# A change to a kernel

A Trainium2 kernel in raw Bass. Each change is traced through the code before it is run; then its result is given, and at the end why.

## The inputs

From the reference program:

~~~python
kernel_name = 'mk_seq_preln_d2_jaxref_r8_10a7f3'
~~~

The reference program's inputs, by name, type and shape:

~~~text
L0_attn_x: float32 [4, 512, 256]
L0_attn_Wq: float32 [256, 256]
L0_attn_Wk: float32 [256, 256]
L0_attn_Wv: float32 [256, 256]
L0_attn_Wo: float32 [256, 256]
L0_ffn_W_up: float32 [1024, 256]
L0_ffn_W_gate: float32 [1024, 256]
L0_ffn_W_down: float32 [256, 1024]
L1_attn_w_qkv: float32 [768, 256]
L1_attn_b_qkv: float32 [768]
L1_attn_w_out: float32 [256, 256]
L1_attn_b_out: float32 [256]
L1_ffn_gate_w: float32 [16, 256]
L1_ffn_gate_b: float32 [16]
L1_ffn_w1_shared: float32 [256, 176]
L1_ffn_w2_shared: float32 [176, 256]
L1_ffn_w3_shared: float32 [256, 176]
L1_ffn_w1_routed: float32 [16, 256, 176]
L1_ffn_w2_routed: float32 [16, 176, 256]
L1_ffn_w3_routed: float32 [16, 256, 176]
~~~

## The kernel

This version passes the check below. Parts that the changes do not touch are left out, as marked.

~~~python
from contextlib import ExitStack
import concourse.bass as bass
from concourse import mybir
ALU = mybir.AluOpType
ACT = mybir.ActivationFunctionType
F32 = mybir.dt.float32
F32R = mybir.dt.float32r
BF16 = mybir.dt.bfloat16
X = mybir.AxisListType.X
P = 128
D = 256
KH = D // P
B, T = 4, 512
TJ = T // P
NTOK = B * T
NH, HD = 16, 16
# ... lines 17 to 20 left out
FM = FF // P
NE, EH = 16, 176
HID = NE * EH
TOP_K = 4
PAIR = 2 * P
NPAIRS = 1 + HID // PAIR
GROUP = 16
NEG = -1.0e30
# ... lines 29 to 37 stand in the diff
ROUTER_PARTS = 7
ROUTER_PAIR = 1
LN0_AGGR = 4
LAG = 2
T_BANK, PO_BANK = 6, 7
LOGIT_BANK = PO_BANK
TURN_AT = ((0, 0), (1, 1), (2, 1), (3, 1))
def attention_order():
    order = []
    for s in range(-1, NP + LAG + 1):
# ... lines 48 to 52 left out
        for u in range(TJ):
            for place in range(3):
                for kind, p, at in turns:
                    if at == (u, place) and (kind == "turn_out" or 0 <= p < NP):
# ... lines 57 to 82 left out
def load_expert_step(sp, wstage, u, slot, w1, w3, w2, done):
    ats = [w1[:, bass.ts(u, PAIR)], w3[:, bass.ts(u, PAIR)], w2[bass.ts(u, PAIR), :]]
    for k in range(3):
        sp.dma_start(wstage[:, slot, k], ats[k].rearrange("(c p) n -> p c n", p=P)).then_inc(done, 16)
def layers(nc, x, wqkv0, wo0, w_up, w_gate, w_down, wqkv1, bqk1, bv1, wo1, bo1, gate_w, gate_b,
           w1, w3, w2, x3_d, routing_d, stage, below, absout, xt4, big, wstage, kept):
    with ExitStack() as ctx:
        def sb(name, shape, dt=F32):
            return ctx.enter_context(nc.sbuf_tensor(name, shape, dt))
        def sem(name):
            return ctx.enter_context(nc.semaphore(name))
        ps = ctx.enter_context(nc.psum_tensor("ps", [P, 8, 512], F32))
        wq0 = sb("wq0", [P, 2, KH, 3 * D], F32R)
        wo0s = sb("wo0s", [P, 2, KH, D], F32R)
        wq1 = sb("wq1", [P, 2, KH, 3 * D], F32R)
        wo1s = sb("wo1s", [P, 2, KH, D], F32R)
        gws = sb("gws", [P, 2, KH, NE], F32R)
        tup = sb("tup", [P, KH, FF], F32R)
        tgate = sb("tgate", [P, KH, FF], F32R)
# ... lines 102 to 110 left out
        bv = sb("bv", [P, 2])
        bo = sb("bo", [P, D])
        gb = sb("gb", [P, NE])
        ident = sb("ident", [P, P])
# ... lines 115 to 122 left out
        xt = sb("xt", [P, 2, KH, T], F32R)
        xt0 = sb("xt0", [P, 2, KH, T], F32R)
# ... lines 125 to 155 left out
        ptr = big[:, 4096:8192].rearrange("p (l m t) -> p l m t", l=2, m=TJ)
        q1 = qv[:, 0:2 * T].rearrange("p (a t) -> p a t", a=2)
        q2 = qv[:, 2 * T:4 * T].rearrange("p (a t) -> p a t", a=2)
        v1 = qv[:, :].rearrange("p (l j n) -> p l j n", l=2, j=TJ)
        gated = pt[:, 0]
        hid = pt[:, 1]
        p1 = pt[:, 0:2].rearrange("p a h t -> p (a h) t")
        def by_tokens(bank):
            return ps[:, bank].rearrange("p (k t) -> p k t", k=KH)
# ... lines 165 to 184 left out
        xt_psum = sem("xt_psum")
        xt_hi = sem("xt_hi")
        xt_lo = sem("xt_lo")
# ... lines 188 to 208 left out
        h_hi = sem("h_hi")
        h_lo = sem("h_lo")
        down_psum = sem("down_psum")
        x2_ready = sem("x2_ready")
        qk1_psum = sem("qk1_psum")
        qk1_hi = sem("qk1_hi")
        qk1_lo = sem("qk1_lo")
# ... lines 216 to 221 stand in the diff
        exp1_done = sem("exp1_done")
        ri1_done = sem("ri1_done")
        p1_ready = sem("p1_ready")
        pt1_psum = sem("pt1_psum")
        pt1_hi = sem("pt1_hi")
        pt1_lo = sem("pt1_lo")
        out1_psum = sem("out1_psum")
# ... lines 229 to 239 left out
        N_ROUTE = 8 + 2 * TJ
# ... lines 241 to 250 left out
        def _(sp):
            def load_weights(n):
                sp.dma_start(staged(n), loads[n].rearrange("(c p) n -> p c n", p=P)).then_inc(
                    w_loaded[n % 2], 16)
            sp.dma_start(xin[:], x[0:T, :].rearrange("(j p) n -> p j n", p=P)).then_inc(x_loaded, 16)
            load_weights(0)
            load_weights(1)
            sp.dma_start(bqk[:], bqk1).then_inc(bias_loaded, 16)
            sp.dma_start(bv[:], bv1).then_inc(bias_loaded, 16)
            sp.dma_start(bo[:], bo1.to_broadcast([P, D])).then_inc(bias_loaded, 16)
            sp.dma_start(gb[:], gate_b.to_broadcast([P, NE])).then_inc(bias_loaded, 16)
            sp.wait_ge(qkv0_split, 2)
            load_weights(2)
            for n in range(3, len(loads)):
                sp.wait_ge(split_end, n - 2)
                load_weights(n)
            def batch(b, more):
                x3_rows = x3_d[bass.ts(b, T), :].rearrange("(j p) n -> p j n", p=P)
                if more:
                    x_rows = x[bass.ts(b + 1, T), :].rearrange("(j p) n -> p j n", p=P)
                    sp.wait_ge(x1_ready, b * TJ + TJ)
                    sp.dma_start(xin[:], x_rows).then_inc(x_loaded, 16)
                sp.wait_ge(x3_ready, b * TJ + TJ)
                sp.dma_start(x3_rows, xres[:]).then_inc(x3_stored, 16)
# ... lines 275 to 281 stand in the diff
            sp.wait_ge(x3_stored, 16 * B)
        @block.gpsimd
        def _(pool):
            def rstd_of(count, k):
                for g in range(2):
                    tiles = slice(2 * g, 2 * g + 2)
                    pool.wait_ge(aggr_done[k], TJ * count - 2 + 2 * g)
                    pool.tensor_tensor(vareps[:, k, tiles], mv[:, k, tiles, 1], epsc[:, tiles], ALU.add)\
# ... lines 290 to 293 left out
            pool.memset(ident[:], 0.0).then_inc(const_zero, 1)
# ... lines 295 to 300 left out
            for m in (ident, identb):
# ... lines 302 to 318 left out
            def prepare_weights():
                parts = {1: wo0s, 2: wq1, 3: wo1s, 4: gws}
                for n, w in parts.items():
# ... lines 322 to 324 left out
                    pool.tensor_tensor(w[:, 1], staged(n), w[:, 0].bitcast(F32), ALU.subtract).then_inc(split_end, 1)
                for k in range(3):
                    pool.wait_ge(abs_summed, k + 1)
                    pool.partition_all_reduce(abstot[:, k:k + 1], abssum[:, k:k + 1], P,
                                              bass.bass_isa.ReduceOp.add).then_inc(scale_step, 1)
                    pool.wait_ge(scale_step, 4 * k + 1)
                    pool.tensor_scalar(tscale[:, k:k + 1], abstot[:, k:k + 1], 1.0 / (FF * D), TEPS,
                                       ALU.mult, ALU.add).then_inc(scale_step, 1)
                    pool.wait_ge(scale_step, 4 * k + 2)
                    pool.tensor_scalar(thalf[:, k:k + 1], tscale[:, k:k + 1], 0.5, 0.0,
                                       ALU.mult, ALU.add).then_inc(scale_step, 1)
                    pool.tensor_scalar(tnhalf[:, k:k + 1], tscale[:, k:k + 1], -0.5, 0.0,
                                       ALU.mult, ALU.add).then_inc(scale_step, 1)
# ... lines 338 to 347 left out
            def rest(b, more):
                rstd_of(b * 3 + 1, 1)
                for m in range(FM):
                    pool.wait_ge(hid_done, b * FM + m + 1)
                    pool.wait_ge(h_hi, b * FM + m + 1)
                    pool.tensor_tensor(hs[:, 1, m], hid[:, m % 2], hs[:, 0, m].bitcast(F32), ALU.subtract)\
                        .then_inc(h_lo, 1)
                    if m == LN0_AGGR and more:
                        rstd_of(b + 2, 0)
                rstd_of(b * 3 + 2, 1)
                pool.wait_ge(xn_ready[1], b * 12 + 2 * TJ)
# ... lines 359 to 365 stand in the diff
            pads()
            prepare_weights()
            pool.wait_ge(bias_loaded, 64)
            with pool.Fori(0, B - 1) as b:
                rest(b, True)
            rest(B - 1, False)
        @block.vector
        def _(dve):
# ... lines 374 to 380 left out
            def normalised(count, k, src):
                for j in range(TJ):
                    if j % 2 == 0:
                        dve.wait_ge(rstd_done[k], 2 * count - 1 + j // 2)
                    dve.tensor_scalar(xn[:, j], src[:, j], mv[:, k, j, 0:1], rstd[:, k, j:j + 1],
                                      ALU.subtract, ALU.mult).then_inc(xn_ready[k], 1)
            def tile_statistics(b, n, j, ready):
                dve.wait_ge(ready, b * TJ + j + 1)
# ... lines 389 to 403 stand in the diff
                dve.tensor_tensor(xt[:, 1, :, at], by_tokens(XT_BANK[t] + g), xt[:, 0, :, at].bitcast(F32),
                                  ALU.subtract).then_inc(xt_lo, 1)
            def low_halves0(b):
                for g in range(2):
                    at = slice(HALF * g, HALF * (g + 1))
                    dve.wait_ge(xt0_hi, b * 2 + g + 1)
                    dve.tensor_tensor(xt0[:, 1, :, at], by_tokens(XT0_BANK + g),
                                      xt0[:, 0, :, at].bitcast(F32), ALU.subtract).then_inc(xt0_lo, 1)
            def low_heads(b, j):
                dve.wait_ge(qk_hi, b * 8 + 2 * j + 2)
                bank = ps[:, 2 * (j % 2)].rearrange("p (h c) -> p h c", h=2 * NH)
                dve.tensor_tensor(qkt[:, j, 0:NH, Q_LO:Q_LO + HD], bank[:, 0:NH],
                                  qkt[:, j, 0:NH, 0:HD].bitcast(F32), ALU.subtract).then_inc(qk_lo, 1)
                dve.tensor_tensor(qkt[:, j, NH:2 * NH, K_LO:K_LO + HD], bank[:, NH:2 * NH],
                                  qkt[:, j, NH:2 * NH, 0:HD].bitcast(F32), ALU.subtract).then_inc(qk_lo, 1)
            def attention(b, first):
                for event in ORDER:
                    kind, p, u = event
                    if kind == "turn_k":
# ... lines 423 to 426 left out
                        if event == NORM3_AT and not first:
                            low_norm3(b - 1)
                    elif kind == "score":
# ... lines 430 to 434 left out
                        if u == TJ - 1:
# ... lines 436 to 439 left out
                            dve.tensor_tensor(qkt[:, :, 2 * p:2 * p + 2, AUX + 1], negm[:, p % 2],
                                              aux.bitcast(F32), ALU.subtract).then_inc(m_ready, 1)
                        if first and (p, u) in TERNARY_AT:
# ... lines 443 to 445 left out
                            dve.scalar_tensor_tensor(w[:, :, :].rearrange("p c n -> p (c n)"), stage[:, (UP + k) % 2],
                                                     thalf[:, k:k + 1], below[:, k % 2], ALU.is_gt, ALU.subtract)\
                                .then_inc(split_end, 1)
                        if not first and p >= ROUTER_PAIR and TJ * (p - ROUTER_PAIR) + u < ROUTER_PARTS:
# ... lines 450 to 460 left out
                    if event == Z_AT:
                        low_half(b, XT_Z, 0)
                low_half(b, XT_Z, 1)
                if not first:
                    dve.wait_ge(x3_stored, b * 16)
                for j in range(TJ):
                    dve.wait_ge(attn_psum, b * TJ + j + 1)
                    dve.tensor_tensor(xres[:, j], ps[:, WO_BANK[j], 0:D], xin[:, j], ALU.add).then_inc(x1_ready, 1)
                    if j:
                        tile_statistics(b, 1, j - 1, x1_ready)
            def feed_forward(b, more):
# ... lines 472 to 486 left out
                for j in range(TJ):
                    dve.wait_ge(down_psum, b * TJ + j + 1)
                    if j == 0:
                        dve.wait_ge(ternary, 1)
                    dve.scalar_tensor_tensor(xres[:, j], ps[:, 4 + j, 0:D], tsgd[:, 0:1], xres[:, j],
                                             ALU.mult, ALU.add).then_inc(x2_ready, 1)
                    if j:
                        tile_statistics(b, 2, j - 1, x2_ready)
            def second_attention(b):
                for m in range(4):
# ... lines 497 to 506 stand in the diff
                    dve.wait_ge(nm1_part, b * TJ + j + 1)
                    dve.tensor_scalar(nm1s[:, j:j + 1], nm1[:, j:j + 1], 1.0 / 16, None, ALU.mult)\
                        .then_inc(nm1_ready, 1)
                def normalise(j):
                    dve.wait_ge(exp1_done, b * TJ + j + 1)
                    dve.reciprocal(ri1[:, j:j + 1], rs1[:, j:j + 1]).then_inc(ri1_done, 1)
                    dve.wait_ge(ri1_done, b * TJ + j + 1)
                    dve.tensor_scalar(p1[:, j], p1[:, j], ri1[:, j:j + 1], None, ALU.mult).then_inc(p1_ready, 1)
                for j in range(TJ):
# ... lines 516 to 528 stand in the diff
                        dve.wait_ge(bias_added, b + 1)
                    dve.tensor_tensor(xres[:, j], ps[:, 4 + j, 0:D], xres[:, j], ALU.add).then_inc(x3_ready, 1)
                    if j:
                        tile_statistics(b, 3, j - 1, x3_ready)
            def low_norm3(b):
                for g in range(2):
                    low_tokens(b, XT_LN3, g)
            def router(b, part):
                at = b * N_ROUTE
                s = score[:, :, 0:NE]
                if part == 0:
                    dve.wait_ge(elog_done, b + 1)
                    dve.tensor_scalar(prob[:], elog[:], 1.0, None, ALU.add).then_inc(route, 1)
                    dve.wait_ge(route, at + 1)
                    dve.reciprocal(elog[:], prob[:]).then_inc(route, 1)
                elif part == 1:
                    dve.wait_ge(route, at + 2)
                    dve.tensor_tensor(s, elog[:], gb[:].rearrange("p (a e) -> p a e", a=1).to_broadcast(
                        [P, TJ, NE]), ALU.add).then_inc(route, 1)
                elif part == 2:
                    dve.wait_ge(route, at + 3)
# ... lines 550 to 552 left out
                elif part == 3:
                    dve.wait_ge(route, at + 3 + TJ)
                    dve.tensor_reduce(topsum[:], top8[:, :, 0:TOP_K], X, ALU.add).then_inc(route, 1)
                    dve.tensor_copy(top4[:, :, 0:TOP_K], top8[:, :, 0:TOP_K]).then_inc(route, 1)
                elif part == 4:
                    dve.wait_ge(route, at + 5 + TJ)
# ... lines 559 to 561 left out
                elif part == 5:
                    dve.wait_ge(route, at + 6 + 2 * TJ)
                    dve.tensor_tensor(prob[:], others[:, :, 0:NE], s, ALU.not_equal).then_inc(route, 1)
                    dve.wait_ge(route, at + 7 + 2 * TJ)
                    dve.tensor_tensor(prob[:], prob[:], s, ALU.mult).then_inc(route, 1)
                else:
                    dve.wait_ge(route, at + 8 + 2 * TJ)
                    dve.tensor_tensor(probs[:], prob[:], topinv[:].rearrange(
                        "p (j a) -> p j a", a=1).to_broadcast([P, TJ, NE]), ALU.mult).then_inc(probs_ready, 1)
            def rest(b, more):
                tile_statistics(b, 1, TJ - 1, x1_ready)
                normalised(b * 3 + 1, 1, xres)
                for g in range(2):
                    low_tokens(b, XT_LN1, g)
# ... lines 576 to 580 left out
                for g in range(2):
                    low_tokens(b, XT_LN2, g)
# ... lines 583 to 599 left out
            dve.tensor_tensor(wq0[:, 1], staged(0), wq0[:, 0].bitcast(F32), ALU.subtract).then_inc(qkv0_split, 1)
            low_halves0(0)
            for j in range(TJ):
                low_heads(0, j)
            attention(0, True)
            dve.wait_ge(bias_loaded, 64)
            with dve.Fori(0, B - 1) as b:
                rest(b, True)
                attention(b + 1, False)
            rest(B - 1, False)
            for part in range(ROUTER_PARTS):
# ... lines 611 to 623 stand in the diff
                act.activation(xt[:, 0, :, at], by_tokens(XT_BANK[t] + g), ACT.Copy).then_inc(xt_hi, 1)
            def high_halves0(b):
                for g in range(2):
                    at = slice(HALF * g, HALF * (g + 1))
                    act.wait_ge(xt0_psum, b * 2 + g + 1)
                    act.activation(xt0[:, 0, :, at], by_tokens(XT0_BANK + g), ACT.Copy).then_inc(xt0_hi, 1)
            def high_heads(b):
                for j in range(TJ):
                    act.wait_ge(qkv_psum, b * TJ + j + 1)
                    bank = ps[:, 2 * (j % 2)].rearrange("p (h a c) -> p h a c", h=2 * NH, a=1)
                    act.activation(qkt[:, j, 0:NH, 0:AUX].rearrange("p h (a c) -> p h a c", c=HD)[:, :, 0:3:2],
                                   bank[:, 0:NH].to_broadcast([P, NH, 2, HD]), ACT.Copy).then_inc(qk_hi, 1)
                    act.activation(qkt[:, j, NH:2 * NH, 0:AUX].rearrange("p h (a c) -> p h a c", c=HD)[:, :, 0:2],
                                   bank[:, NH:2 * NH].to_broadcast([P, NH, 2, HD]), ACT.Copy).then_inc(qk_hi, 1)
                    act.activation(vh[:, j, :, 0:HD], ps[:, 2 * (j % 2) + 1, 0:D].rearrange("p (h c) -> p h c", h=NH),
                                   ACT.Copy).then_inc(v_ready, 1)
            def keep_routing(b):
                rows = routing_d[:, bass.ts(b, T)].rearrange("(e g) n -> e g n", e=NE)
                act.wait_ge(probt_psum, b + 1)
                act.activation(probt[:], ps[0:NE, T_BANK], ACT.Copy).then_inc(probt_ready, 1)
# ... lines 644 to 646 left out
            def attention(b, first):
                for event in ORDER:
                    kind, p, u = event
                    if kind in ("turn_k", "turn_q", "turn_shifted_q"):
# ... lines 651 to 664 left out
                        act.activation(to, ps[0:rows, T_BANK], ACT.Copy).then_inc(turn_read, 1)
                        if event == NORM3_AT and not first:
# ... lines 667 to 676 left out
                    elif kind == "copy_out":
# ... lines 678 to 680 left out
                        act.activation(ot[:, p % 2], ps[:, PO_BANK], ACT.Copy).then_inc(out_copied, 1)
                    if first and event in ABS_AT:
# ... lines 683 to 686 left out
                    if event == LOGITS_AT and not first:
                        keep_norm3(b - 1)
                    if event == Z_AT:
                        if not first:
                            act.wait_ge(kept, b * 32 - 16)
                        high_half(b, XT_Z, 0)
                high_half(b, XT_Z, 1)
                if not first:
                    keep_routing(b - 1)
            def feed_forward(b):
                def high(m):
                    act.wait_ge(hid_done, b * FM + m + 1)
                    act.activation(hs[:, 0, m], hid[:, m % 2], ACT.Copy).then_inc(h_hi, 1)
# ... lines 700 to 702 left out
                    if m >= 2:
                        act.wait_ge(hid_done, b * FM + m - 1)
                    act.activation(gated[:, r], ps[:, 2 * r], ACT.Silu, scale=tscale[:, 0:1]).then_inc(silu_done, 1)
                    if m:
                        high(m - 1)
                high(FM - 1)
            def second_attention(b):
# ... lines 710 to 727 stand in the diff
                feed_forward(b)
                if more:
                    high_halves0(b + 1)
                for g in range(2):
                    high_tokens(b, XT_LN2, g)
                second_attention(b)
                if more:
# ... lines 735 to 738 left out
            def high_norm3(b):
                for g in range(2):
                    high_tokens(b, XT_LN3, g)
            def keep_norm3(b):
                act.wait_ge(xt_lo, b * 2 * NXT + 2 * NXT)
                act.dma_start(xt4[:, bass.ts(b, 2 * KH)].bitcast(F32), xt[:].rearrange("p l k t -> p (l k) t").bitcast(F32))\
# ... lines 745 to 749 left out
            act.activation(wq0[:, 0], staged(0), ACT.Copy).then_inc(qkv0_split, 1)
# ... lines 751 to 754 left out
            with act.Fori(0, B - 1) as b:
                rest(b, True)
                attention(b + 1, False)
            rest(B - 1, False)
            act.wait_ge(kept, 32 * B - 16)
            keep_routing(B - 1)
        @block.tensor
        def _(pe):
            def turn_half(bank, kh, src):
                for j in range(TJ):
                    mm = pe.transpose(ps[:, bank + kh, P * j:P * (j + 1)], src[:, j, P * kh:P * (kh + 1)], ident[:])
                mm.then_inc(xt_psum, 1)
            def turn_norm(bank, done, ready, count):
                for j in range(TJ):
                    pe.wait_ge(ready, count + j + 1)
                    for kh in range(KH):
                        mm = pe.transpose(by_tokens(bank + j // 2)[:, kh, P * (j % 2):P * (j % 2 + 1)],
                                          xn[:, j, P * kh:P * (kh + 1)], ident[:])
                    if j % 2:
                        mm.then_inc(done, 1)
            def halves_ready(b, t):
                for kh in range(KH):
                    pe.wait_ge(xt_lo, b * 2 * NXT + 2 * t + kh + 1)
            def product(out, left, right, start=True, stop=True):
                terms = [(l, r, kh) for kh in range(KH) for l, r in ((0, 0), (1, 0), (0, 1))]
                for n, (l, r, kh) in enumerate(terms):
                    mm = pe.matmul(out, left(l, kh), right(r, kh), start=start and n == 0,
                                   stop=stop and n == len(terms) - 1)
                return mm
            def x_tile(j):
                return lambda part, kh: xt[:, part, kh, P * j:P * (j + 1)]
            def turn_norm0(b):
                turn_norm(XT0_BANK, xt0_psum, xn_ready[0], b * TJ)
            def project(b):
                for kh in range(KH):
# ... lines 790 to 800 left out
            def turn_probs(b):
                pe.wait_ge(probs_ready, b + 1)
                for j in range(TJ):
                    mm = pe.transpose(ps[0:NE, T_BANK, P * j:P * (j + 1)], probs[:, j], ident[:])
                mm.then_inc(probt_psum, 1)
            def turn_norm3(b):
                turn_norm(XT_BANK[XT_LN3], xt_psum, xn_ready[1], b * 12 + 2 * TJ)
            def attention(b, first):
                pe.wait_ge(qk_lo, b * 8 + 8)
                pe.wait_ge(pads_ready, b * 3 + 3)
                for event in ORDER:
                    kind, p, u = event
                    if kind.startswith("turn"):
# ... lines 814 to 820 left out
                        for j in range(TJ):
# ... lines 822 to 826 left out
                            mm = pe.transpose(ps[:, T_BANK, P * j:P * (j + 1)], src, ident[:])
                        mm.then_inc(turned, 1)
                    elif kind in ("score", "scoreT"):
# ... lines 830 to 839 left out
                        for h, keys in enumerate((ka, kb)):
                            if kind == "score":
# ... lines 842 to 844 left out
                                mm = pe.matmul(ps[:, 2 * s + h, d:d + P], identb[:], mask_q[:],
                                               start=False, stop=True)
                            else:
# ... lines 848 to 850 left out
                                mm = pe.matmul(ps[:, 2 * s + h, 0:P], identb[:], mask_k[:],
                                               start=False, stop=True)
                        mm.then_inc(scored if kind == "score" else scored_t, 1)
                    elif kind == "value":
# ... lines 855 to 857 left out
                        if n == 0 and not first:
# ... lines 859 to 861 left out
                        for h in range(2):
                            at = 32 * (2 * (p % 2) + h)
                            mm = pe.matmul(ps[at:at + 32, PO_BANK, P * u:T], vh[:, u, 2 * p + h],
                                           pt[:, n % 3, h, 0:w], start=u == 0, stop=u == TJ - 1)
                        mm.then_inc(pv_done, 1)
                    if not first and event == NORM3_AT:
                        turn_norm3(b - 1)
                    if not first and event == LOGITS_AT:
                        logits(b - 1)
                    if event == Z_AT:
                        pe.wait_ge(turn_read, b * N_TURN_READS + turn_reads(("turn_out", 1, 0)))
                        turn_half(XT_BANK[XT_Z], 0, xn)
                pe.wait_ge(turn_read, b * N_TURN_READS + N_TURN_READS)
                turn_half(XT_BANK[XT_Z], 1, xn)
                if not first:
                    turn_probs(b - 1)
                pe.wait_ge(split_end, 1)
                for kh in range(KH):
                    pe.wait_ge(xt_lo, b * 2 * NXT + 2 * XT_Z + kh + 1)
                    for j in range(TJ):
                        for l, r in ((0, 0), (1, 0), (0, 1)):
                            mm = pe.matmul(ps[:, WO_BANK[j], 0:D], x_tile(j)(l, kh), wo0s[:, r, kh],
                                           start=kh == 0 and l == 0 and r == 0, stop=kh == 1 and r == 1)
                        if kh == 1:
                            mm.then_inc(attn_psum, 1)
                if not first:
                    pe.wait_ge(probt_ready, b)
            def feed_forward(b):
                halves_ready(b, XT_LN1)
                pe.wait_ge(split_end, 7)
                def down(m):
                    pe.wait_ge(h_lo, b * FM + m + 1)
                    for j in range(TJ):
                        for part in range(2):
                            mm = pe.matmul(ps[:, 4 + j, 0:D], hs[:, part, m, P * j:P * (j + 1)], tdown[:, m],
                                           start=m == 0 and part == 0, stop=m == FM - 1 and part == 1)
                        if m == FM - 1:
                            mm.then_inc(down_psum, 1)
                for m in range(FM + 2):
                    if m < FM:
# ... lines 902 to 904 left out
                        for w, bank in ((tup, 2 * r), (tgate, 2 * r + 1)):
                            for kh in range(KH):
                                for part in range(2):
                                    mm = pe.matmul(ps[:, bank], w[:, kh, P * m:P * (m + 1)], xt[:, part, kh],
                                                   start=kh == 0 and part == 0, stop=kh == 1 and part == 1)
                            mm.then_inc(up_psum, 1)
                    if m >= 2:
                        down(m - 2)
            def second_attention(b, more):
                halves_ready(b, XT_LN2)
                pe.wait_ge(split_end, 2)
                for m in range(4):
                    if more and m == XT0_BANK:
# ... lines 918 to 947 stand in the diff
                pe.wait_ge(split_end, 4)
                for j in range(TJ):
                    mm = product(ps[:, LOGIT_BANK, NE * j:NE * (j + 1)], x_tile(j), lambda part, kh: gws[:, part, kh])
                mm.then_inc(logits_psum, 1)
            def rest(b, more):
                turn_norm(XT_BANK[XT_LN1], xt_psum, xn_ready[1], b * 12 + 0)
                feed_forward(b)
                if more:
                    turn_norm0(b + 1)
                turn_norm(XT_BANK[XT_LN2], xt_psum, xn_ready[1], b * 12 + 4)
# ... lines 958 to 969 left out
            with pe.Fori(0, B - 1) as b:
                rest(b, True)
                attention(b + 1, False)
            rest(B - 1, False)
            turn_probs(B - 1)
def experts(nc, w1, w3, w2, x3_d, routing_d, xt4, wstage, kept, out):
    with ExitStack() as ctx:
        def sb(name, shape, dt=F32):
            return ctx.enter_context(nc.sbuf_tensor(name, shape, dt))
        def sem(name):
            return ctx.enter_context(nc.semaphore(name))
        ps = ctx.enter_context(nc.psum_tensor("eps", [P, 8, 512], F32))
        routing = sb("routing", [P, 2, 2, NTOK])
        x3 = sb("x3", [P, NTOK // P, D])
        acc = sb("acc", [P, KH, NTOK])
        ident = sb("eident", [P, P])
        w13s = sb("w13s", [P, 2, 2, 2, KH, PAIR], F32R)
        w2s = sb("w2s", [P, 2, 2, 2, D], F32R)
# ... lines 988 to 991 left out
        ys = sb("ys", [P, 4, 2, T], F32R)
# ... lines 993 to 1004 left out
        y_hi = sem("y_hi")
        y_lo = sem("y_lo")
        y_used = sem("y_used")
        half_psum = sem("half_psum")
        acc_zeroed = sem("acc_zeroed")
        acc_done = sem("acc_done")
        acc_turned = sem("acc_turned")
# ... lines 1012 to 1017 stand in the diff
            step(0, 0)
            with eng.Fori(0, LOOPS) as k:
                step(2 * k + 1, 1)
                step(2 * k + 2, 0)
            step(NPAIRS - 1, 1)
        @block.sync
        def _(sp):
            def load_routing(u, slot):
                for s in range(2):
                    at = (2 * u + s - 2) * (P // GROUP)
                    rows = routing_d[bass.ds(at, P // GROUP), :].rearrange("(g a) n -> g a n", a=1)
                    sp.dma_start(routing[:, slot, s], rows.to_broadcast([P // GROUP, GROUP, NTOK]))\
                        .then_inc(routing_loaded[slot], 16)
            def load(u, slot):
                sp.wait_ge(y_ready, NU * (u - 1))
                load_expert_step(sp, wstage, u, slot, w1, w3, w2, w_loaded[slot])
                load_routing(u, slot)
            sp.wait_ge(kept, 32 * B)
            load_routing(1, 1)
            sp.dma_start(x3[:], x3_d.rearrange("(j p) n -> p j n", p=P)).then_inc(x3_loaded, 16)
            with sp.Fori(1, LOOPS + 1) as k:
                load(2 * k, 0)
                load(2 * k + 1, 1)
            for c in range(B):
                sp.wait_ge(summed, c + 1)
                sp.dma_start(out[bass.ts(c, T), :].rearrange("(j p) n -> p j n", p=P),
                             x3[:, TJ * c:TJ * (c + 1)]).then_inc(stored, 16)
            sp.wait_ge(stored, 16 * B)
        @block.gpsimd
        def _(pool):
            pool.memset(ident[:], 0.0).then_inc(zeroed, 1)
            pool.wait_ge(zeroed, 1)
            pool.affine_select(out=ident[:], in_=ident[:], compare_op=ALU.not_equal, fill=1.0, base=0,
                               pattern=[[-1, P]], channel_multiplier=1).then_inc(ident_ready, 1)
            def split_low(u, slot):
                pool.wait_ge(w_hi, 2 * u + 2)
                pool.tensor_tensor(w13s[:, slot, 1], wstage[:, slot, 0:2], w13s[:, slot, 0].bitcast(F32),
                                   ALU.subtract).then_inc(w_lo, 1)
                pool.tensor_tensor(w2s[:, slot, 1], wstage[:, slot, 2], w2s[:, slot, 0].bitcast(F32), ALU.subtract)\
                    .then_inc(w_lo, 1)
            def step(u, slot):
                for n in range(NU):
                    pool.wait_ge(y_hi, NU * u + n + 1)
                    pool.tensor_tensor(ys[:, n % 4, 1], y[:, n % 2], ys[:, n % 4, 0].bitcast(F32), ALU.subtract)\
                        .then_inc(y_lo, 1)
                    if n == 3 and not (isinstance(u, int) and u == NPAIRS - 1):
                        split_low(u + 1, 1 - slot)
# ... lines 1065 to 1067 left out
        def _(act):
            def split(slot, round_):
                if round_ is not None:
                    act.wait_ge(w_loaded[slot], 48 * round_)
                act.activation(w13s[:, slot, 0], wstage[:, slot, 0:2], ACT.Copy).then_inc(w_hi, 1)
                act.activation(w2s[:, slot, 0], wstage[:, slot, 2], ACT.Copy).then_inc(w_hi, 1)
            def step(u, slot, next_round, shared=False, last=False):
                for n in range(NU):
                    r = n % 2
                    act.wait_ge(up_psum, NU * u + n + 1)
                    if shared:
# ... lines 1079 to 1081 left out
                    else:
                        act.activation(h1[:, r], ps[:, 3 * r], ACT.Copy).then_inc(h1_copied, 1)
# ... lines 1084 to 1086 left out
                    if not (shared and n < 4):
                        act.wait_ge(y_used, NU * u + n - 3)
                    act.activation(ys[:, n % 4, 0], y[:, r], ACT.Copy).then_inc(y_hi, 1)
                    if n == 3 and not last:
                        if not shared:
                            act.wait_ge(y_used, NU * u)
                        split(1 - slot, next_round)
            split(0, None)
            step(0, 0, None, shared=True)
            with act.Fori(0, LOOPS) as k:
                step(2 * k + 1, 1, k + 1)
                step(2 * k + 2, 0, k + 1)
            step(NPAIRS - 1, 1, None, last=True)
        @block.vector
# ... lines 1101 to 1110 stand in the diff
                for n in range(NU):
                    r = n % 2
                    dve.wait_ge(h1_copied, NU * u + n + 1)
                    if shared:
                        if n >= 2:
                            dve.wait_ge(y_lo, n - 1)
                        dve.tensor_tensor(y[:, r], ps[:, 3 * r + 1], h1[:, r], ALU.mult).then_inc(y_ready, 1)
                    else:
                        dve.tensor_tensor(gate[:, r], ps[:, 3 * r + 1], h1[:, r], ALU.mult).then_inc(gate_done, 1)
                        if n == 0:
                            dve.wait_ge(routing_loaded[slot], 32 * routed_round)
                        dve.wait_ge(y_lo, NU * u + n - 1)
                        dve.wait_ge(silu_done, NU * (u - 1) + n + 1)
                        tokens = bass.ts(n // 2, T)
                        dve.tensor_tensor(y[:, r], routing[:, slot, n % 2, tokens], act_h[:, r], ALU.mult)\
                            .then_inc(y_ready, 1)
                    if n % 2 and not (shared and n == 1):
                        c = n // 2 - 1
                        if c < 0:
                            accumulate(B * u - 1, B - 1)
                        else:
                            accumulate(B * u + c, c)
            dve.memset(acc[:], 0.0).then_inc(acc_zeroed, 1)
            dve.wait_ge(acc_zeroed, 1)
            step(0, 0, None)
            with dve.Fori(0, LOOPS) as k:
                step(2 * k + 1, 1, k + 1)
                step(2 * k + 2, 0, k + 1)
            step(NPAIRS - 1, 1, LOOPS + 1)
            accumulate(B * NPAIRS - 1, B - 1)
            dve.wait_ge(x3_loaded, 16)
            for c in range(B):
                dve.wait_ge(acc_turned, c + 1)
                rows = x3[:, TJ * c:TJ * (c + 1)]
                at = 4 * (c % 2)
                dve.tensor_tensor(rows, ps[:, at:at + 2].rearrange("p a (j n) -> p (a j) n", j=2), rows, ALU.add)\
                    .then_inc(summed, 1)
        @block.tensor
        def _(pe):
            def up(u, slot, n):
                r, c, s = n % 2, n // 2, n % 2
                shared = isinstance(u, int) and u == 0
                if not (shared and n < 2):
                    pe.wait_ge(y_ready, NU * u + n - 1)
                if n == 0:
                    pe.wait_ge(w_hi, 2 * u + 2)
                    pe.wait_ge(w_lo, 2 * u + 2)
                for k in range(2):
                    terms = [(l, q, kh) for kh in range(KH) for l, q in ((0, 0), (1, 0), (0, 1))]
                    for i, (l, q, kh) in enumerate(terms):
                        mm = pe.matmul(ps[:, 3 * r + k], w13s[:, slot, l, k, kh, P * s:P * (s + 1)],
                                       xt4[:, 2 * KH * c + KH * q + kh], start=i == 0, stop=i == len(terms) - 1)
                mm.then_inc(up_psum, 1)
# ... lines 1164 to 1175 stand in the diff
                mm.then_inc(y_used, 1)
            def step(u, slot):
                shared = isinstance(u, int) and u == 0
                for n in range(NU):
                    up(u, slot, n)
                    if n >= 2:
                        down(u, slot, n - 2)
                    elif not shared:
                        down(u - 1, 1 - slot, NU - 2 + n)
# ... lines 1185 to 1187 left out
            pe.wait_ge(ident_ready, 1)
            for c in range(B):
                pe.wait_ge(acc_done, 2 * (B * (NPAIRS - 1) + c + 1))
                if c == 0:
                    pe.wait_ge(y_ready, NU * NPAIRS)
                if c >= 2:
                    pe.wait_ge(summed, c - 1)
                for j in range(TJ):
                    for half in range(KH):
                        at = D * (j % 2) + P * half
                        first = T * c + P * j
                        mm = pe.transpose(ps[:, 4 * (c % 2) + j // 2, at:at + P], acc[:, half, first:first + P],
                                          ident[:])
                mm.then_inc(acc_turned, 1)
def program(nc, t, out):
    x3_d = nc.dram_tensor("x3_kept", [NTOK, D], F32).ap()
    routing_d = nc.dram_tensor("routing_kept", [HID // GROUP, NTOK], F32).ap()
    with ExitStack() as ctx:
        with nc.sbuf_tensor("stage", [P, 2, 2048], F32) as stage, nc.sbuf_tensor("below", [P, 2, 2048], BF16) as below, \
                nc.sbuf_tensor("absout", [P, 2048], BF16) as absout:
            pass
        xt4 = ctx.enter_context(nc.sbuf_tensor("xt4", [P, B * 2 * KH, T], F32R))
        with nc.sbuf_tensor("wstage", [P, 2, 3, 2, PAIR], F32) as wstage:
            pass
        big = ctx.enter_context(nc.sbuf_tensor("big", [P, 8192], F32R))
# ... lines 1213 to 1217 left out
def kernel(**inputs):
# ... lines 1219 to 1222 left out
    def padded(shared, axis):
        fill = [(0, 0), (0, 0)]
        fill[axis] = (0, PAIR - EH)
        return np.pad(shared, fill)
# ... lines 1227 to 1253 left out
    return r.results[0]["out"].reshape(B, T, D)
~~~

## The check

Each version is built for the chip and then run in the instruction-level simulator with its race detector on. The run must end, and the outputs must be finite and agree with the reference within bounds. A version can fail by a data race, a semaphore race, a deadlock, NaN or inf, wrong values, a read of memory that it has not written, or a refusal by the build. The simulator fills memory that was never written with NaN and refuses most reads of bytes that still belong to an earlier tile. The race detector takes semaphore waits and drains, with what follows from them, as order. Queue order serves between TensorE's matmuls and transposes, except in the row-tile case below; on another engine it does not order a compute instruction's write after an earlier compute instruction's read, whatever the distance. It also counts as data races, when nothing orders them, two engines on one PSUM bank and 32-partition quadrant, reads included; two matmuls from different row tiles of one tiling mode into one bank and quadrant; and two Pool instructions in which different Q7 cores both read or both write the same 16 partitions, the cores being counted from each operand's start partition. A wait on an engine's compute instruction covers its earlier compute instructions. Most reads of SBUF or PSUM bytes last written under another tensor's name are refused, padding included.

## Change 1, to the kernel above

~~~diff
--- before.py
+++ after.py
@@ -29,9 +29,9 @@
 EPS = 1e-5
 TEPS = 1e-8
 LOGIT_PAD = 20
-XT_Z, XT_LN1, XT_LN2, XT_CTX, XT_LN3 = range(5)
-NXT = 5
-XT_BANK = {XT_Z: 2, XT_LN1: 0, XT_LN2: 0, XT_CTX: 0, XT_LN3: 4}
+XT_Z, XT_LN1, XT_LN2, XT_LN3 = range(4)
+NXT = 4
+XT_BANK = {XT_Z: 2, XT_LN1: 0, XT_LN2: 0, XT_LN3: 4}
 XT0_BANK = 2
 WO_BANK = (4, 5, 0, 1)
 HALF = T // 2
@@ -216,6 +216,9 @@
         v1_psum = sem("v1_psum")
         v1_hi = sem("v1_hi")
         v1_lo = sem("v1_lo")
+        ctx_psum = sem("ctx_psum")
+        ctx_hi = sem("ctx_hi")
+        ctx_lo = sem("ctx_lo")
         s1_psum = sem("s1_psum")
         nm1_part = sem("nm1_part")
         nm1_ready = sem("nm1_ready")
@@ -275,7 +278,7 @@
             with sp.Fori(0, B - 1) as b:
                 batch(b, True)
             batch(B - 1, False)
-            sp.wait_ge(xt_psum, (B - 1) * 2 * NXT + 2 * XT_CTX + 2)
+            sp.wait_ge(ctx_psum, 2 * B)
             load_expert_step(sp, wstage, 0, 0, w1, w3, w2, first_loaded)
             load_expert_step(sp, wstage, 1, 1, w1, w3, w2, first_loaded)
             sp.wait_ge(first_loaded, 96)
@@ -359,7 +362,7 @@
                 pool.tensor_tensor(xres[:], xres[:], bo[:].rearrange("p (a n) -> p a n", a=1).to_broadcast([P, TJ, D]),
                                    ALU.add).then_inc(bias_added, 1)
                 if more:
-                    pool.wait_ge(xt_psum, b * 2 * NXT + 2 * XT_CTX + 2)
+                    pool.wait_ge(ctx_psum, b * 2 + 2)
                     pool.tensor_tensor(pfence[:], epsc[:, 0:1], epsc[:, 0:1], ALU.add)
                     pads()
                 rstd_of(b * 3 + 3, 1)
@@ -389,15 +392,10 @@
                 statistics(1, j, xres)
                 if j % 2:
                     aggregate(b * 3 + n, 1, (j - 1, j))
-            def low_half(b, t, kh, bias=None):
-                bank = ps[:, XT_BANK[t] + kh]
+            def low_half(b, t, kh):
                 dve.wait_ge(xt_hi, b * 2 * NXT + 2 * t + kh + 1)
-                if bias is None:
-                    dve.tensor_tensor(xt[:, 1, kh], bank, xt[:, 0, kh].bitcast(F32), ALU.subtract)\
-                        .then_inc(xt_lo, 1)
-                else:
-                    dve.scalar_tensor_tensor(xt[:, 1, kh], bank, bias, xt[:, 0, kh].bitcast(F32),
-                                             ALU.add, ALU.subtract).then_inc(xt_lo, 1)
+                dve.tensor_tensor(xt[:, 1, kh], ps[:, XT_BANK[t] + kh], xt[:, 0, kh].bitcast(F32), ALU.subtract)\
+                    .then_inc(xt_lo, 1)
             def low_tokens(b, t, g):
                 at = slice(HALF * g, HALF * (g + 1))
                 dve.wait_ge(xt_hi, b * 2 * NXT + 2 * t + g + 1)
@@ -497,10 +495,12 @@
                     dve.wait_ge(qk1_hi, b * 4 + m + 1)
                     dve.scalar_tensor_tensor(qk1[:, 1, m], ps[:, m], bqk[:, m:m + 1], qk1[:, 0, m].bitcast(F32),
                                              ALU.add, ALU.subtract).then_inc(qk1_lo, 1)
-                for j in range(TJ):
+                def low_values(j):
                     dve.wait_ge(v1_hi, b * TJ + j + 1)
                     dve.tensor_tensor(v1[:, 1, j], ps[:, 4 + j, 0:D], v1[:, 0, j].bitcast(F32), ALU.subtract)\
                         .then_inc(v1_lo, 1)
+                low_values(0)
+                low_values(1)
                 def maximum(j):
                     dve.wait_ge(s1_psum, b * TJ + j + 1)
                     dve.tensor_reduce(nm1[:, j:j + 1], ps[:, j], X, ALU.max, negate=True).then_inc(nm1_part, 1)
@@ -516,13 +516,21 @@
                     maximum(j)
                     if j:
                         normalise(j - 1)
+                low_values(2)
                 normalise(TJ - 1)
-                for i in range(TJ):
-                    dve.wait_ge(pt1_hi, b * TJ + i + 1)
-                    dve.tensor_tensor(ptr[:, 1, i], ps[:, 4 + i], ptr[:, 0, i].bitcast(F32), ALU.subtract)\
-                        .then_inc(pt1_lo, 1)
-                for kh in range(KH):
-                    low_half(b, XT_CTX, kh, bv[:, kh:kh + 1])
+                low_values(3)
+                for g in range(2):
+                    for c in range(2):
+                        dve.wait_ge(pt1_hi, b * 4 + 2 * g + c + 1)
+                        at = (slice(None), slice(2 * c, 2 * c + 2), slice(HALF * g, HALF * (g + 1)))
+                        dve.tensor_tensor(ptr[:, 1][at], by_tokens(4 + 2 * g + c), ptr[:, 0][at].bitcast(F32),
+                                          ALU.subtract).then_inc(pt1_lo, 1)
+                for g in range(2):
+                    for kh in range(KH):
+                        dve.wait_ge(ctx_hi, b * 4 + 2 * g + kh + 1)
+                        dve.scalar_tensor_tensor(xt[:, 1, kh, HALF * g:HALF * (g + 1)], by_tokens(g)[:, kh],
+                                                 bv[:, kh:kh + 1], xt[:, 0, kh, HALF * g:HALF * (g + 1)].bitcast(F32),
+                                                 ALU.add, ALU.subtract).then_inc(ctx_lo, 1)
                 for j in range(TJ):
                     dve.wait_ge(out1_psum, b * TJ + j + 1)
                     if j == 0:
@@ -611,13 +619,9 @@
                 router(B - 1, part)
         @block.scalar
         def _(act):
-            def high_half(b, t, kh, bias=None):
-                bank = ps[:, XT_BANK[t] + kh]
+            def high_half(b, t, kh):
                 act.wait_ge(xt_psum, b * 2 * NXT + 2 * t + kh + 1)
-                if bias is None:
-                    act.activation(xt[:, 0, kh], bank, ACT.Copy).then_inc(xt_hi, 1)
-                else:
-                    act.activation(xt[:, 0, kh], bank, ACT.Identity, bias=bias).then_inc(xt_hi, 1)
+                act.activation(xt[:, 0, kh], ps[:, XT_BANK[t] + kh], ACT.Copy).then_inc(xt_hi, 1)
             def high_tokens(b, t, g):
                 at = slice(HALF * g, HALF * (g + 1))
                 act.wait_ge(xt_psum, b * 2 * NXT + 2 * t + g + 1)
@@ -710,18 +714,27 @@
                 for m in range(4):
                     act.wait_ge(qk1_psum, b * 4 + m + 1)
                     act.activation(qk1[:, 0, m], ps[:, m], ACT.Identity, bias=bqk[:, m:m + 1]).then_inc(qk1_hi, 1)
-                for j in range(TJ):
+                def high_values(j):
                     act.wait_ge(v1_psum, b * TJ + j + 1)
                     act.activation(v1[:, 0, j], ps[:, 4 + j, 0:D], ACT.Copy).then_inc(v1_hi, 1)
-                for j in range(TJ):
+                high_values(0)
+                high_values(1)
+                for j in range(TJ):
+                    if j >= 2:
+                        high_values(j)
                     act.wait_ge(nm1_ready, b * TJ + j + 1)
                     act.activation(p1[:, j], ps[:, j], ACT.Exp, bias=nm1s[:, j:j + 1], scale=1.0 / 16,
                                    accum_out=rs1[:, j:j + 1]).then_inc(exp1_done, 1)
-                act.wait_ge(pt1_psum, b * TJ + TJ)
-                for i in range(TJ):
-                    act.activation(ptr[:, 0, i], ps[:, 4 + i], ACT.Copy).then_inc(pt1_hi, 1)
-                for kh in range(KH):
-                    high_half(b, XT_CTX, kh, bv[:, kh:kh + 1])
+                for g in range(2):
+                    act.wait_ge(pt1_psum, b * TJ + 2 * g + 2)
+                    for c in range(2):
+                        act.activation(ptr[:, 0, 2 * c:2 * c + 2, HALF * g:HALF * (g + 1)], by_tokens(4 + 2 * g + c),
+                                       ACT.Copy).then_inc(pt1_hi, 1)
+                for g in range(2):
+                    act.wait_ge(ctx_psum, b * 2 + g + 1)
+                    for kh in range(KH):
+                        act.activation(xt[:, 0, kh, HALF * g:HALF * (g + 1)], by_tokens(g)[:, kh], ACT.Identity,
+                                       bias=bv[:, kh:kh + 1]).then_inc(ctx_hi, 1)
             def rest(b, more):
                 for g in range(2):
                     high_tokens(b, XT_LN1, g)
@@ -918,30 +931,39 @@
                         pe.wait_ge(xt0_lo, b * 2 + 4)
                     product(ps[:, m], lambda part, kh: wq1[:, part, kh, P * m:P * (m + 1)],
                             lambda part, kh: xt[:, part, kh]).then_inc(qk1_psum, 1)
-                for j in range(TJ):
+                def values(j):
                     product(ps[:, 4 + j, 0:D], x_tile(j), lambda part, kh: wq1[:, part, kh, 2 * D:3 * D])\
                         .then_inc(v1_psum, 1)
+                values(0)
+                values(1)
                 pe.wait_ge(qk1_lo, b * 4 + 4)
                 for j in range(TJ):
                     product(ps[:, j], lambda part, kh: qk1[:, part, kh, P * j:P * (j + 1)],
                             lambda part, kh: qk1[:, part, 2 + kh]).then_inc(s1_psum, 1)
-                pe.wait_ge(v1_lo, b * TJ + TJ)
-                for j in range(TJ):
+                values(2)
+                values(3)
+                for j in range(TJ):
+                    if j % 2 == 0:
+                        pe.wait_ge(v1_lo, b * TJ + j + 2)
                     pe.wait_ge(p1_ready, b * TJ + j + 1)
                     for i in range(TJ):
-                        mm = pe.transpose(ps[:, 4 + i, P * j:P * (j + 1)], p1[:, j, P * i:P * (i + 1)], ident[:])
+                        mm = pe.transpose(by_tokens(4 + 2 * (j // 2) + i // 2)[:, i % 2, P * (j % 2):P * (j % 2 + 1)],
+                                          p1[:, j, P * i:P * (i + 1)], ident[:])
                     mm.then_inc(pt1_psum, 1)
-                for hh in range(KH):
-                    for i in range(TJ):
-                        if hh == 0:
-                            pe.wait_ge(pt1_lo, b * TJ + i + 1)
-                        for l, r in ((0, 0), (1, 0), (0, 1)):
-                            mm = pe.matmul(ps[:, hh], v1[:, l, i, P * hh:P * (hh + 1)], ptr[:, r, i],
-                                           start=i == 0 and l == 0 and r == 0, stop=i == TJ - 1 and r == 1)
-                    mm.then_inc(xt_psum, 1)
-                halves_ready(b, XT_CTX)
+                for g in range(2):
+                    pe.wait_ge(pt1_lo, b * TJ + 2 * g + 2)
+                    for hh in range(KH):
+                        at = slice(HALF * g, HALF * (g + 1))
+                        for i in range(TJ):
+                            for l, r in ((0, 0), (1, 0), (0, 1)):
+                                mm = pe.matmul(by_tokens(g)[:, hh], v1[:, l, i, P * hh:P * (hh + 1)], ptr[:, r, i, at],
+                                               start=i == 0 and l == 0 and r == 0, stop=i == TJ - 1 and r == 1)
+                        if hh == KH - 1:
+                            mm.then_inc(ctx_psum, 1)
                 pe.wait_ge(split_end, 3)
                 for j in range(TJ):
+                    if j % 2 == 0:
+                        pe.wait_ge(ctx_lo, b * 4 + j + 2)
                     product(ps[:, 4 + j, 0:D], x_tile(j), lambda part, kh: wo1s[:, part, kh]).then_inc(out1_psum, 1)
             def logits(b):
                 halves_ready(b, XT_LN3)
@@ -1012,6 +1034,7 @@
         summed = sem("summed")
         stored = sem("stored")
         block = ctx.enter_context(nc.Block())
+        SUM_BANKS = ((6, 7), (2, 5))
         NU = 2 * B
         LOOPS = (NPAIRS - 2) // 2
         def steps(eng, step):
@@ -1101,10 +1124,10 @@
         def _(dve):
             def accumulate(c, chunk):
                 dve.wait_ge(half_psum, c + 1)
-                dve.tensor_tensor(acc[:, 0, bass.ts(chunk, T)], ps[:, 6], acc[:, 0, bass.ts(chunk, T)], ALU.add)\
+                dve.tensor_tensor(acc[:, 0, bass.ts(chunk, T)], ps[:, SUM_BANKS[chunk % 2][0]], acc[:, 0, bass.ts(chunk, T)], ALU.add)\
                     .then_inc(acc_done, 1)
                 dve.wait_ge(y_used, 2 * c + 2)
-                dve.tensor_tensor(acc[:, 1, bass.ts(chunk, T)], ps[:, 7], acc[:, 1, bass.ts(chunk, T)], ALU.add)\
+                dve.tensor_tensor(acc[:, 1, bass.ts(chunk, T)], ps[:, SUM_BANKS[chunk % 2][1]], acc[:, 1, bass.ts(chunk, T)], ALU.add)\
                     .then_inc(acc_done, 1)
             def step(u, slot, routed_round):
                 shared = isinstance(u, int) and u == 0
@@ -1164,12 +1187,12 @@
             def down(u, slot, n):
                 c, s = n // 2, n % 2
                 shared = isinstance(u, int) and u == 0
-                if s == 0 and not (shared and n == 0):
-                    pe.wait_ge(acc_done, 2 * (B * u + c))
+                if s == 0 and not (shared and c < 2):
+                    pe.wait_ge(acc_done, 2 * (B * u + c - 1))
                 pe.wait_ge(y_lo, NU * u + n + 1)
                 for half in range(KH):
                     for l, q in ((0, 0), (1, 0), (0, 1)):
-                        mm = pe.matmul(ps[:, 6 + half], w2s[:, slot, l, s, P * half:P * (half + 1)], ys[:, n % 4, q],
+                        mm = pe.matmul(ps[:, SUM_BANKS[c % 2][half]], w2s[:, slot, l, s, P * half:P * (half + 1)], ys[:, n % 4, q],
                                        start=s == 0 and l == 0 and q == 0, stop=s == 1 and q == 1)
                     if s == 1 and half == 0:
                         mm.then_inc(half_psum, 1)
~~~

### Trace

1. Hunks in order.
 - Constants: XT_CTX removed, XT_LN3 becomes 3, NXT becomes 4.
 - Semaphores ctx_psum, ctx_hi and ctx_lo added.
 - sync and gpsimd: the waits on xt_psum for the context become ctx_psum waits.
 - vector `low_half`: bias form removed. `second_attention`: values split in two pairs, ptr low halves by token half, context low halves by token half (banks 0, 1), ctx_lo.
 - scalar: the matching high halves, pt1_hi and ctx_hi.
 - tensor: values 2 and 3 after the scores, p1 transposes packed in banks 4+2g+c, context groups in `by_tokens(g)`, ctx_psum, ctx_lo waits.
 - experts: SUM_BANKS ((6,7),(2,5)), `accumulate` and `down` alternate banks, and the acc_done wait drops by one chunk.

2. Counts on the xt semaphores. Z, LN1, LN2 and LN3 give two increments each, 8 per batch, which equals 2*NXT. For b=0, `halves_ready(b, XT_LN3)` waits for xt_lo 7 and 8, and `keep_norm3` waits for b*8+8 = 8. For b=3 they are 31, 32 and 32. LN3 of batch b precedes Z of batch b+1 if NORM3_AT precedes Z_AT; ORDER's generator is partly left out, but the change does not touch it. The counts agree.

3. ctx_psum rises once per g, 2 per batch: gpsimd waits b*2+2, sync waits 2*B = 8, the last value. Both new waits cover the last context matmul of the batch, as the old ones did.

4. Does the values/scores reordering deadlock? PE: values 0, 1 (banks 4, 5), wait qk1_lo b*4+4, scores 0..3 (banks 0..3), values 2, 3 (banks 6, 7). ACT: v0, v1, exp0, exp1, v2, exp2, v3, exp3. DVE: low v0, v1, max0, max1, norm0, max2, norm1, max3, norm2, low v2, norm3, low v3. ACT's v2 needs v1_psum b*4+3, which PE gives without waiting for any exp. DVE's low v2 needs ACT's v2, which needs nm1_ready for tiles 0 and 1 at most, already given. norm3 needs exp3, which needs nm1_ready b*4+4, given by max3. No cycle.

5. Do the p1 transposes overwrite unread values? At j=0, `pe.wait_ge(v1_lo, b * TJ + j + 2)` covers low v0 and v1, each behind its high copy, so banks 4 and 5 are free. At j=2 the wait is b*4+4, and banks 6 and 7 are free. Token slab: j=3, i=2 goes to bank 4+2+1 = 7, slab 0, columns 128..255. ACT reads g=1, c=1 as `by_tokens(7)` into ptr blocks 2 and 3, tokens 256..511. The layout matches.

6. ptr halves, bank sharing. ACT copies all of `by_tokens(4 + 2 * g + c)` in one activation and increments pt1_hi. DVE reads that same bank after b*4+2g+c+1. ACT has by then moved to another bank. PE writes 6 and 7 while ACT may read 4 and 5: disjoint banks. This closes.

7. Context product on PE. For g=0 both hh groups go to bank 0, slabs of 256 columns. The hh=0 group ends before hh=1 starts, so the start flag of hh=1 clears bits but leaves hh=0's data, as the Trainium skill's PSUM page states (bits are cleared, not data). Scores in bank 0 were read by max0 and exp0, both behind p1_ready. ctx_psum rises after hh=1. The write side is sound.

8. Context reads: what keeps ACT and DVE off one bank? ACT, after ctx_psum b*2+g+1, runs
 `act.activation(xt[:, 0, kh, ...], by_tokens(g)[:, kh], ACT.Identity, bias=...).then_inc(ctx_hi, 1)` for kh=0 and then kh=1, with no wait between. DVE runs `dve.wait_ge(ctx_hi, b * 4 + 2 * g + kh + 1)` and then reads `by_tokens(g)[:, kh]`.
 For b=0, g=0: ACT kh=0 reads bank 0 columns 0..255, and ctx_hi becomes 1. DVE is released at 1 and reads bank 0 columns 0..255. ACT's kh=1 reads bank 0 columns 256..511, all 128 partitions, at the same time. ACT waits for nothing from DVE before kh=1, and DVE does not wait for ctx_hi 2 before its first read. The two reads are unordered.

9. Could some indirect order exist? ACT's next wait is ctx_psum b*2+2 before g=1, after the kh=1 read. DVE's kh=0 read has only the ctx_hi ≥ 1 wait. No path joins them. The Trainium skill's PSUM page says that two engines in one bank and quadrant collide at disjoint columns too, reads against reads included, and the check counts exactly that. By contrast, in the old form kh=0 and kh=1 lay in banks 0 and 1, because the bank was `XT_BANK[t] + kh`. Also `low_heads` waits for qk_hi b*8+2j+2, behind both ACT reads of its bank. The same collision repeats at g=1 in bank 1 (ctx_hi 3) and in every batch.

10. Output product. `pe.wait_ge(ctx_lo, b * 4 + j + 2)` at j=0 covers tokens 0..255 of both kh, and at j=2 all four. The overwritten banks 4..7 were read behind pt1_lo b*4+4. xt is overwritten by ACT only behind ctx_psum, after PE's last values product. This part closes.

11. Expert sums. `up` uses banks 3r+k: 0, 1, 3, 4, so 2 and 5 are free during the loop. `down` at c waits for acc_done 2*(B*u+c-1): at u=0, c=2 that is 2, chunk 0 done, which is the previous user of banks 6 and 7. At u=1, c=0 it is 6, chunk 2 done. Right.

12. Expert tail. The transposes go to `4 * (c % 2) + j // 2`: banks 0, 1 for c=0, and banks 4, 5 for c=1. Bank 5 now also holds the last chunk's (chunk 3) half-1 sum. For c=1 PE waits only for acc_done 2*(B*(NPAIRS-1)+2), chunk 1 done, which `down` at c=3 already required. DVE's final `accumulate(B * NPAIRS - 1, B - 1)` reads bank 5 after y_used reaches its last value. No printed line holds the transpose of c=1, j=2 behind that read; lines 1185 to 1187 are left out. This is a second hazard, an overwrite of an unread sum, met far later.

13. Weighing. No deadlock, refusal or unwritten read appears in the printed lines before the context stage. The first fault is ACT's kh=1 read of bank 0 beside DVE's kh=0 read in batch 0, unordered on every schedule because the program holds no edge. The bank 5 overwrite in the tail is of the same class. The forecast is a data race by PSUM bank conflict.

Verdict before the run: it fails with a data race (chance of passing: 3 in 100).

### Result

The version failed with a data race.

~~~text
PsumBankConflict: PSUM bank conflict (core 0): DVE READ(ps) and the earlier Activation READ(ps) both use PSUM bank 0, partitions 0-31, and nothing orders them: the earlier instruction is Activation instruction #120 and engine DVE is only synchronized with Activation instructions through #119.
Prior Instruction I-1817 : ACT Activation out=[dt.float32r@xt_set+512:[[2048, 128], [1, 256]]] in=[dt.float32@ps_set+256:[[4096, 128], [1, 256]], dt.float32@bv_set+1:[[2, 128], [1, 1]], 1, 0] func=ActivationFunctionType.Identity  update:S[ctx_hi]++1
Current Instruction I-849 : DVE TensorScalarPtr wait:S[ctx_hi]>=R[DVE_tmp_725] out=[dt.float32r@xt_set+1024:[[2048, 128], [1, 256]]] in=[dt.float32@ps_set:[[4096, 128], [1, 256]], dt.float32@bv_set:[[2, 128], [1, 1]], dt.float32@xt_set:[[2048, 128], [1, 256]]] op0=AluOpType.add reverse0=False op1=AluOpType.subtract reverse1=False apply_transpose=False is_tensor_scalar_addr=False is_scalar_tensor_tensor=True is_tensor_tensor_scan=False negate_second_output=False  update:S[ctx_lo]++1
~~~

## Trying a fix

Step 8 found this: Activation #120 (I-1817, `ps_set+256`) is ACT's kh=1 read of bank 0; DVE's I-849 is its kh=0 read, released through #119. DVE must wait for both copies. Step 12's bank 5 slip is mended by moving odd tail chunks to banks 3 and 4.

~~~diff
--- before.py
+++ after.py
@@ -528,5 +528,5 @@
                 for g in range(2):
                     for kh in range(KH):
-                        dve.wait_ge(ctx_hi, b * 4 + 2 * g + kh + 1)
+                        dve.wait_ge(ctx_hi, b * 4 + 2 * g + 2)
                         dve.scalar_tensor_tensor(xt[:, 1, kh, HALF * g:HALF * (g + 1)], by_tokens(g)[:, kh],
                                                  bv[:, kh:kh + 1], xt[:, 0, kh, HALF * g:HALF * (g + 1)].bitcast(F32),
@@ -1166,5 +1166,5 @@
                 dve.wait_ge(acc_turned, c + 1)
                 rows = x3[:, TJ * c:TJ * (c + 1)]
-                at = 4 * (c % 2)
+                at = 3 * (c % 2)
                 dve.tensor_tensor(rows, ps[:, at:at + 2].rearrange("p a (j n) -> p (a j) n", j=2), rows, ALU.add)\
                     .then_inc(summed, 1)
@@ -1220,5 +1220,5 @@
                         at = D * (j % 2) + P * half
                         first = T * c + P * j
-                        mm = pe.transpose(ps[:, 4 * (c % 2) + j // 2, at:at + P], acc[:, half, first:first + P],
+                        mm = pe.transpose(ps[:, 3 * (c % 2) + j // 2, at:at + P], acc[:, half, first:first + P],
                                           ident[:])
                 mm.then_inc(acc_turned, 1)
~~~

Counts 2 and 4 per batch put both ACT reads of bank g before DVE's; ACT needs nothing from DVE there, so no cycle arises. In the tail, `y_ready` at NU*NPAIRS follows the last reads of banks 3 and 4, and bank 5 stays with the last sum. PE and DVE use the same new banks. The remaining risk is a later fault in lines left out. Chance of passing: 88 in 100.

The patched version passed the check.

The run confirms that both mends pass the check together; it was not run on a chip. Raising the wait to `2 * g + 2` cures the fault with real order, giving up only the overlap of DVE's kh=0 read with ACT's kh=1 read, which was the collision itself. The move to banks 3 and 4 keeps SUM_BANKS; no run tested it alone, so its need is not proven, and step 12 leaned on left-out lines.

## Why change 1 failed

The deciding rule is in the check and the Trainium skill's PSUM page: two engines may not be in one bank and quadrant at once, even for reads at disjoint columns. Before the change, kh chose the bank through `XT_BANK[t] + kh`, which kept the engines apart. The page measured `PSUM_COLLISION`, status 1004 and mostly wrong data for colliding readers, so on a chip overlapping reads would put the results at risk.

The trace in hindsight. The forecast was right. Steps 8 and 9 decided it, and the message confirms their pair, bank and order. The batch 0 in step 8 is a hand run that the message does not name. Step 12's second fault is not in this message and was not run alone; it also leans on left-out lines, as the step says. The patched version does not have it, since `3 * (c % 2) + j // 2` keeps the c=1 transposes clear of the last sum. The results do not settle whether step 12's hazard alone would have failed.

To carry over. When a repacking puts pieces that had separate PSUM banks into one bank, recheck every wait that releases a second engine after the first piece's read: each of the first engine's accesses to that bank and quadrant must be covered by it, or be ordered after the second engine's access. Recheck later users of any bank that newly holds sums.
